# A change to a kernel

A Trainium2 kernel in raw Bass. Each change is traced through the code before it is run; then its result is given, and at the end why.

## The inputs

From the reference program:

~~~python
kernel_name = 'mk_xattn_ffn_d1_seqx_r8_d1fa62'
~~~

The reference program's inputs, by name, type and shape:

~~~text
x: float32 [32, 56, 128]
ctx_1024: float32 [32, 1500, 128]
mask_Bx1xS2_ik1: int32 [32, 1, 1500]
L0_xattn_Wq: float32 [128, 128]
L0_xattn_bq: float32 [128]
L0_xattn_Wk: float32 [128, 128]
L0_xattn_bk: float32 [128]
L0_xattn_Wv: float32 [128, 128]
L0_xattn_bv: float32 [128]
L0_xattn_Wo: float32 [128, 128]
L0_xattn_bo: float32 [128]
L0_xattn_g0: float32 [128]
L0_xattn_beta0: float32 [128]
L0_ffn_norm_weight: float32 [128]
L0_ffn_router_w: float32 [8, 128]
L0_ffn_sw1: float32 [128, 512]
L0_ffn_sb1: float32 [512]
L0_ffn_sw2: float32 [512, 128]
L0_ffn_sb2: float32 [128]
L0_ffn_ew1: float32 [8, 128, 512]
L0_ffn_eb1: float32 [8, 512]
L0_ffn_ew2: float32 [8, 512, 128]
L0_ffn_eb2: float32 [8, 128]
~~~

## The kernel

This version passes the check below.

~~~python
import concourse.bass as bass
from concourse import mybir
from contextlib import ExitStack
F32 = mybir.dt.float32
F32R = mybir.dt.float32r
BF16 = mybir.dt.bfloat16
I32 = mybir.dt.int32
ALU = mybir.AluOpType
ACT = mybir.ActivationFunctionType
AX = mybir.AxisListType
P = 128
B, SQ, D = 32, 56, 128
SK = 1500
HID = 512
NE = 8
NX = NE + 1
HALF = 64
PAIRS = B // 2
GP = 4
GROUPS = PAIRS // GP
GT = GP * 2 * SQ
PT2 = 2 * SQ
KC = (SK + P - 1) // P
KF = KC - 1
KT = SK - KF * P
SC = 3
SN = SK // SC
MC = HID // P
UNITS = NX * MC
LAG = 3
STEPS = UNITS + LAG
HR = 4
SCALE = 1.0 / float(D) ** 0.5
MASKED = -1.0e30
LN_EPS = 1e-5
RMS_EPS = 1e-8
PLAN = [(0, 3, 3), (5, 3, 3), (5, 3, 3), (5, 4, 2)]
assert sum(map(sum, PLAN)) == STEPS
FROM = [sum(map(sum, PLAN[:q])) for q in range(GP)]
EXP_AFTER = [1, 1, 1, 1]
HI0 = [2, 4]
POOL_LO = [0, 1, 3]
DVE_HI = HI0 + [FROM[q] + PLAN[q][0] + i for q in range(1, GP) for i in range(1, 4) if FROM[q] + PLAN[q][0] + i < UNITS]
def build(nc, x, ctx_in, ctxT_in, mask, mats_d, cols_d, rows_d, sw1, sw2, sb2, ew1, ew2, eb2, out):
    es = ExitStack()
    with es:
        def sb(name, shape, dt=F32):
            return es.enter_context(nc.sbuf_tensor(name, shape, dt))
        def ps(name, shape, dt=F32):
            return es.enter_context(nc.psum_tensor(name, shape, dt))
        def sem(name):
            return es.enter_context(nc.semaphore(name))
        mbias_d = nc.dram_tensor("mbias_scratch", [B, SK], BF16, kind="Internal").ap()
        comb_d = nc.dram_tensor("comb_scratch", [GROUPS, NE * GT], F32, kind="Internal").ap()
        mats = sb("mats_sb", [P, 5 * P])
        WqT_s, WkT_s, WvT_s, Wo_s, ident = (mats[:, i * P:(i + 1) * P] for i in range(5))
        rows = sb("rows_sb", [P, 3 * D])
        bo_bc, g0_bc, beta_bc = (rows[:, i * D:(i + 1) * D] for i in range(3))
        X = sb("X_sb", [P, PAIRS, D])
        ctxT = sb("ctxT_sb", [P, 2, 2, SK])
        ctxN = sb("ctxN_sb", [P, 2, 2, KC, D])
        mb = sb("mb_sb", [P, 2, SK], BF16)
        S = sb("S_sb", [P, SK])
        PT = sb("PT_sb", [P, KC, P])
        wh = sb("wh_sb", [P, NX, 2 * HID], F32R)
        wl = sb("wl_sb", [P, NX, 2 * HID], F32R)
        comb_bc = sb("comb_bc_sb", [P, NE * GT])
        qT = sb("qT_sb", [P, GP * P])
        xn0 = sb("xn0_sb", [P, GP, D])
        xn0T = sb("xn0T_sb", [P, GP * P])
        y_last = xn0T[:, :].rearrange("p (c h) -> p c h", h=HALF)
        xn = sb("xn_sb", [P, GP, D])
        xT = sb("xT_sb", [P, GT])
        xh = sb("xh_sb", [P, GT], F32R)
        xl = sb("xl_sb", [P, GT], F32R)
        Hf = sb("Hf_sb", [P, 2, GT])
        Hh = sb("Hh_sb", [P, HR, GT], F32R)
        Hl = sb("Hl_sb", [P, HR, GT], F32R)
        acc = sb("acc_sb", [P, GP, 2, HALF])
        tmp = sb("tmp_sb", [P, 2, GT])
        o1 = sb("o1_sb", [P, D])
        o1T = sb("o1T_sb", [P, P])
        a1f = sb("a1f_sb", [P, 4 * D], BF16)
        a1 = a1f[:, 0:2 * D].bitcast(F32)
        a2 = a1f[:, 2 * D:4 * D].bitcast(F32)
        Wqk = sb("Wqk_sb", [P, D])
        Wvo = sb("Wvo_sb", [P, D])
        bv_rep, bq_rep, zero_pp = (tmp[:, 0, i * D:(i + 1) * D] for i in range(3))
        bv_wo = Hf[:, 0, 0:D]
        bvo_bc = sb("bvo_bc_sb", [P, D])
        prod = sb("prod_sb", [P, 3])
        cols = sb("cols_sb", [P, 4 + NE + UNITS])
        bq_c, bk_c, bv_c, nw_c = (cols[:, i:i + 1] for i in range(4))
        rwT = cols[:, 4:4 + NE]
        b1 = cols[:, 4 + NE:4 + NE + UNITS]
        b2 = sb("b2_sb", [NE + 1, D])
        combT = sb("combT_sb", [NE + 1, GP * 2, HALF])
        combJ = sb("combJ_sb", [NE * GP, PT2])
        mi = S[:, 0:B * SK // P].bitcast(I32)
        mf = a1f[:, 0:B * SK // P]
        mneg = sb("mneg_sb", [P, GP])
        low = sb("low_sb", [PT2, NE, NE])
        st0 = sb("st0_sb", [P, GP, 6])
        mv0 = sb("mv0_sb", [P, GP, 2])
        ve0 = sb("ve0_sb", [P, GP])
        rs0 = sb("rs0_sb", [P, GP])
        cq = sb("cq_sb", [P, GP])
        pmax = sb("pmax_sb", [P, SC])
        mfull = sb("mfull_sb", [P, 1])
        mc = sb("mc_sb", [P, 1])
        scrap = sb("scrap_sb", [1, 32])
        nbias = sb("nbias_sb", [P, 1])
        rsum = sb("rsum_sb", [P, SC])
        rtot = sb("rtot_sb", [P, 1])
        rinv = sb("rinv_sb", [P, 1])
        st1 = sb("st1_sb", [P, 6])
        mv1 = sb("mv1_sb", [P, 2])
        ve1 = sb("ve1_sb", [P, 1])
        rs1 = sb("rs1_sb", [P, 1])
        st2 = sb("st2_sb", [P, 6])
        mv2 = sb("mv2_sb", [P, 2])
        ve2 = sb("ve2_sb", [P, 1])
        rs2 = sb("rs2_sb", [P, 1])
        el = sb("el_sb", [PT2, GP, NE])
        pr = sb("pr_sb", [PT2, GP, NE])
        cmpg, cmpe = (tmp[0:PT2, i, 0:GP * NE * NE].rearrange("p (g e j) -> p g e j", g=GP, e=NE) for i in range(2))
        comb = sb("comb_sb", [PT2, NE, GP])
        rank = comb[:, :, :].rearrange("p e j -> p (e j)").rearrange("p (j e) -> p j e", e=NE)
        selp = sb("selp_sb", [PT2, GP, NE])
        ssum = sb("ssum_sb", [PT2, GP])
        sden = sb("sden_sb", [PT2, GP])
        sinv = sb("sinv_sb", [PT2, GP])
        SB_ = [ps(f"S{c}_ps", [P, 512]) for c in range(SC)]
        UB = [ps(f"U{c}_ps", [P, 512]) for c in range(2)]
        YB = [ps(f"Y{c}_ps", [P, 512]) for c in range(2)]
        MB = YB[1]
        OM = ps("O_ps", [P, 512])
        OB, AB, RB = OM[:, 0:D], OM[:, D:2 * D], OM[:, 2 * D:3 * D]
        mats_in = sem("mats_in")
        rows_in = sem("rows_in")
        x_in = sem("x_in")
        b2_here = sem("b2_here")
        x1_in = sem("x1_in")
        x_rest_in = sem("x_rest_in")
        x_cleared = sem("x_cleared")
        mask_in = sem("mask_in")
        mbias_made = sem("mbias_made")
        mbias_out = sem("mbias_out")
        ctxT_here = [sem(f"ctxT_here{i}") for i in range(2)]
        ctxN_here = [sem(f"ctxN_here{i}") for i in range(2)]
        mb_here = [sem(f"mb_here{i}") for i in range(2)]
        w_here = [sem(f"w_here{i}") for i in range(3)]
        w_hi = sem("w_hi")
        w_split = sem("w_split")
        pool_init = sem("pool_init")
        dve_init = sem("dve_init")
        setup_mm = sem("setup_mm")
        setup_ev = sem("setup_ev")
        scored = sem("scored")
        masked = sem("masked")
        rsum_read = sem("rsum_read")
        shifted = sem("shifted")
        exped = sem("exped")
        p_turned = sem("p_turned")
        p_copied = sem("p_copied")
        pv_done = sem("pv_done")
        o1_made = sem("o1_made")
        o1_turned = sem("o1_turned")
        o1T_made = sem("o1T_made")
        projected = sem("projected")
        a1_made = sem("a1_made")
        xn_turned = sem("xn_turned")
        routed = sem("routed")
        comb_turned = sem("comb_turned")
        xn0_turned = sem("xn0_turned")
        xn0T_made = sem("xn0T_made")
        q_projected = sem("q_projected")
        q_made = sem("q_made")
        c_projected = sem("c_projected")
        y_turned = sem("y_turned")
        x0_stat = sem("x0_stat")
        x0_rstd = sem("x0_rstd")
        x0_norm = sem("x0_norm")
        xb_made = sem("xb_made")
        cq_made = sem("cq_made")
        a_stat = sem("a_stat")
        a_rstd = sem("a_rstd")
        x1_made = sem("x1_made")
        x1_stat = sem("x1_stat")
        x1_rstd = sem("x1_rstd")
        xn_made = sem("xn_made")
        xT_made = sem("xT_made")
        x_hi = sem("x_hi")
        x_split = sem("x_split")
        el_made = sem("el_made")
        comb_made = sem("comb_made")
        combJ_made = sem("combJ_made")
        combT_clear = sem("combT_clear")
        combT_here = sem("combT_here")
        comb_out = sem("comb_out")
        comb_here = sem("comb_here")
        comb_rest_here = sem("comb_rest_here")
        upped = sem("upped")
        relued = sem("relued")
        h_split = sem("h_split")
        h_split_pool = sem("h_split_pool")
        h_hi = sem("h_hi")
        downed = sem("downed")
        y_read = sem("y_read")
        acc_added = sem("acc_added")
        out_made = sem("out_made")
        out_sent = sem("out_sent")
        dve_step = sem("dve_step")
        def run_bodies(eng, body):
            body("first", 0)
            with eng.Fori(1, GROUPS - 1) as g:
                body("mid", g)
            body("late", GROUPS - 1)
            body("last", GROUPS)
        def has(kind, what):
            if what == "attn":
                return kind != "last"
            if what == "ffn":
                return kind != "first"
            if what == "next_q":
                return kind in ("first", "mid")
        def hi_by_dve(n):
            return n in DVE_HI
        def lo_by_pool(n):
            return n in POOL_LO
        def hi_made(f, n):
            mine = [i for i in range(UNITS) if hi_by_dve(i)]
            return h_hi, f * len(mine) + mine.index(n) + 1
        def lo_made(f, n):
            before = sum(i <= n for i in POOL_LO)
            if lo_by_pool(n):
                return h_split_pool, f * len(POOL_LO) + before
            return h_split, f * (UNITS - len(POOL_LO)) + n + 1 - before
        def weighed_at(n):
            e, late = (n - LAG + 1) // MC - 1, (n - LAG + 1) % MC
            return e if e >= 1 and late == (2 if e == 1 else 0) else 0
        def raw_weights(e):
            return comb_bc[:, (e % 3) * 2 * HID:(e % 3 + 1) * 2 * HID]
        def thirds(q):
            k = {1: 0, 2: 1, GP: 2}.get(q)
            return [] if k is None else list(range(k * NX // 3, (k + 1) * NX // 3))
        def steps_of(q):
            n, out_ = sum(map(sum, PLAN[:q])), []
            for a in PLAN[q]:
                out_.append(list(range(n, n + a)))
                n += a
            return out_
        block = es.enter_context(nc.Block())
        def pair_in(sem_list, g, q, per, ahead=0):
            q += ahead
            return sem_list[q % 2], per * (g * (GP // 2) + q // 2 + 1)
        @block.sync
        def _(sp):
            def load_weights(third):
                for e in range(third * NX // 3, (third + 1) * NX // 3):
                    s1, s2 = (sw1, sw2) if e == 0 else (ew1[e - 1], ew2[e - 1])
                    raw = raw_weights(e)
                    if e >= 3:
                        sp.wait_ge(w_split, e - 2)
                    sp.dma_start(raw[:, 0:HID], s1).then_inc(w_here[e % 3], 16)
                    sp.dma_start(raw[:, HID:2 * HID].rearrange("p (m d) -> p m d", m=MC),
                                 s2.rearrange("(m p) d -> p m d", m=MC)).then_inc(w_here[e % 3], 16)
            def load_x(g0, g1):
                sp.wait_ge(x_cleared, 2)
                for b in range(2):
                    sp.dma_start(X[b * HALF:b * HALF + SQ, g0 * GP:g1 * GP, :], xv[b][:, g0 * GP:g1 * GP, :])\
                        .then_inc(x1_in if g0 == 1 else x_rest_in, 16)
            def load_T(p, slot):
                sp.dma_start(ctxT[:, slot, :, :], ctxT_in[bass.ds(p * 2, 2), :, :].rearrange("b d k -> d b k"))\
                    .then_inc(ctxT_here[slot], 16)
            def load_mb(p, slot):
                for b in range(2):
                    sp.dma_start(mb[b * HALF:(b + 1) * HALF, slot, :],
                                 mbias_d[bass.ds(p * 2 + b, 1), :].broadcast_to([HALF, SK]))\
                        .then_inc(mb_here[slot], 16)
            def load_N(p, slot):
                src = ctx_in[bass.ds(p * 2, 2), :, :]
                sp.dma_start(ctxN[:, slot, :, 0:KF, :],
                             src[:, 0:KF * P, :].rearrange("b (k c) d -> k b c d", c=KF)).then_inc(ctxN_here[slot], 16)
                sp.dma_start(ctxN[0:KT, slot, :, KF, :],
                             src[:, KF * P:SK, :].rearrange("b k d -> k b d")).then_inc(ctxN_here[slot], 16)
            sp.dma_start(mi, mask.rearrange("b o k -> (b o k)").rearrange("(p n) -> p n", p=P)).then_inc(mask_in, 16)
            sp.dma_start(mats[:, :], mats_d).then_inc(mats_in, 16)
            sp.dma_start(cols[:, :], cols_d).then_inc(mats_in, 16)
            xv = x.rearrange("(p b) i d -> b i p d", b=2)
            ov = out.rearrange("(p b) i d -> b i p d", b=2)
            sp.wait_ge(x_cleared, 1)
            for b in range(2):
                sp.dma_start(X[b * HALF:b * HALF + SQ, 0:GP, :], xv[b][:, 0:GP, :]).then_inc(x_in, 16)
            load_T(0, 0)
            sp.wait_ge(mbias_made, 1)
            sp.dma_start(mbias_d.rearrange("b k -> (b k)").rearrange("(p n) -> p n", p=P), mf).then_inc(mbias_out, 16)
            sp.dma_start(rows[:, :], rows_d.rearrange("(o d) -> o d", o=1).broadcast_to([P, 3 * D])).then_inc(rows_in, 16)
            load_N(0, 0)
            sp.wait_ge(mbias_out, 16)
            load_mb(0, 0)
            load_T(1, 1)
            load_mb(1, 1)
            load_N(1, 1)
            def body(kind, g):
                for q in range(GP):
                    p = g * GP + q
                    more = has(kind, "attn") and not (kind == "late" and q >= 2)
                    if q == 1 and has(kind, "ffn"):
                        f = g - 1
                        sp.wait_ge(combJ_made, g)
                        sp.dma_start(comb_d[bass.ds(f, 1), :].rearrange("o (r t) -> (o r) t", t=PT2), combJ[:, :])\
                            .then_inc(comb_out, 16)
                        if kind == "mid":
                            sp.wait_ge(w_split, NX)
                        sp.wait_ge(comb_out, g * 16)
                        for part, here in ((slice(0, 2 * GT), comb_here), (slice(2 * GT, NE * GT), comb_rest_here)):
                            sp.dma_start(comb_bc[:, part], comb_d[bass.ds(f, 1), part]
                                         .broadcast_to([P, part.stop - part.start])).then_inc(here, 16)
                        sp.dma_start(combT[0:NE, :, 0:SQ], comb_d[bass.ds(f, 1), :]
                                     .rearrange("o (e c i) -> (o e) c i", e=NE, i=SQ)).then_inc(combT_here, 16)
                    if more:
                        sp.wait_ge(scored, (p + 1) * SC)
                        load_T(p + 2, q % 2)
                        sp.wait_ge(masked, (p + 1) * SC)
                        load_mb(p + 2, q % 2)
                    if kind == "first" and q == 0:
                        load_x(1, 2)
                    if kind == "first" and q < 3:
                        load_weights(q)
                    if kind == "first" and q == GP - 1:
                        sp.wait_ge(pv_done, p)
                        load_N(p + 1, (q + 1) % 2)
                    if more and not (kind == "first" and q == GP - 2):
                        sp.wait_ge(pv_done, p + 1)
                        load_N(p + 2, q % 2)
                if kind == "first":
                    load_x(2, GROUPS)
                    sp.wait_ge(combT_clear, 1)
                    sp.dma_start(b2[0:NE, :], eb2).then_inc(b2_here, 16)
                    sp.dma_start(b2[NE:NE + 1, :], sb2.rearrange("(o d) -> o d", o=1)).then_inc(b2_here, 16)
                if has(kind, "ffn"):
                    f = g - 1
                    sp.wait_ge(out_made, g + 1)
                    for b in range(2):
                        sp.dma_start(ov[b][:, bass.ds(f * GP, GP), :],
                                     X[b * HALF:b * HALF + SQ, bass.ds(f * GP, GP), :]).then_inc(out_sent, 16)
            run_bodies(sp, body)
            sp.wait_ge(out_sent, GROUPS * 32)
        def has_before(kind, q):
            return q > 0 and has(kind, "attn")
        def pair_of(t, p):
            return t[:, bass.ds(p, 1), :].rearrange("p o d -> p (o d)")
        @block.gpsimd
        def _(pool):
            pool.memset(X[:, 0:GP, :], 0.0).then_inc(x_cleared, 1)
            pool.memset(X[:, GP:PAIRS, :], 0.0).then_inc(x_cleared, 1)
            pool.memset(mneg[:, :], -0.5).then_inc(pool_init, 1)
            pool.memset(low[:, :, :], 1.0).then_inc(pool_init, 1)
            pool.wait_ge(pool_init, 2)
            pool.affine_select(out=low[:, :, :], in_=low[:, :, :], compare_op=ALU.is_ge, fill=0.0, base=-1,
                               pattern=[[1, NE], [-1, NE]], channel_multiplier=0).then_inc(pool_init, 1)
            def next_rstd(at):
                pool.wait_ge(x0_stat, at)
                pool.tensor_tensor(rs0[:, :], ve0[:, :], mneg[:, :], ALU.pow).then_inc(x0_rstd, 1)
            def next_x(g, at, pairs=range(GP)):
                pool.wait_ge(x0_norm, at)
                pool.wait_ge(rows_in, 16)
                for j in pairs:
                    xj = pair_of(X, g * GP + j)
                    pool.tensor_tensor(xj, xj, beta_bc[:, :], ALU.add).then_inc(xb_made, 1)
            next_rstd(1)
            next_x(0, 1)
            def split_lo(e):
                pool.wait_ge(w_hi, e + 1)
                pool.tensor_tensor(wl[:, e, :], raw_weights(e), wh[:, e, :].bitcast(F32), ALU.subtract)\
                    .then_inc(w_split, 1)
            def rstd1(g, q):
                p1 = g * GP + q
                pool.wait_ge(a_stat, p1)
                pool.tensor_tensor(rs1[:, :], ve1[:, :], mneg[:, 0:1], ALU.pow).then_inc(a_rstd, 1)
            def rstd2(g, q):
                p1 = g * GP + q
                pool.wait_ge(x1_stat, p1)
                pool.tensor_tensor(rs2[:, :], ve2[:, :], mneg[:, 0:1], ALU.pow).then_inc(x1_rstd, 1)
            def add_expert(g, e):
                f = g - 1
                pool.wait_ge(y_read, f * NX + e + 1)
                if e > 1:
                    pool.wait_ge(acc_added, f * (NE - 1) + e - 1)
                a = acc[:, :, :, 0:SQ].rearrange("p j b i -> p (j b) i")
                pool.tensor_tensor(a, a, tmp[:, e % 2, :].rearrange("p (c i) -> p c i", i=SQ), ALU.add)\
                    .then_inc(acc_added, 1)
            def body(kind, g):
                for q in range(GP):
                    if has_before(kind, q):
                        rstd1(g, q)
                        if kind == "first" and q == 2:
                            next_x(g + 1, g + 2)
                        if kind == "first":
                            for e in thirds(q)[0:2]:
                                split_lo(e)
                        if kind == "first" and q == 1:
                            next_rstd(g + 2)
                        rstd2(g, q)
                        if kind == "first":
                            for e in thirds(q)[2:3]:
                                split_lo(e)
                    if q == 2 and kind == "mid":
                        next_rstd(g + 2)
                    if has(kind, "ffn"):
                        for i, n in enumerate(sum(steps_of(q), [])):
                            if kind == "mid" and q == GP - 1 and i < GP:
                                next_x(g + 1, g + 2, [i])
                            if lo_by_pool(n):
                                pool.wait_ge(relued, (g - 1) * UNITS + n + 1)
                                if hi_by_dve(n):
                                    pool.wait_ge(*hi_made(g - 1, n))
                                pool.tensor_tensor(Hl[:, n % HR, :], Hf[:, n % 2, :], Hh[:, n % HR, :].bitcast(F32),
                                                   ALU.subtract).then_inc(h_split_pool, 1)
                            if 1 <= weighed_at(n) < NE:
                                add_expert(g, weighed_at(n))
                if has(kind, "attn"):
                    rstd1(g, GP)
                    rstd2(g, GP)
                if kind == "first":
                    for e in thirds(GP):
                        split_lo(e)
            run_bodies(pool, body)
        @block.tensor
        def _(pe):
            mm, tr = pe.matmul, pe.transpose
            pe.wait_ge(mats_in, 32)
            pe.wait_ge(dve_init, 3)
            mm(SB_[0][:, 0:D], WqT_s, WkT_s, start=True, stop=True).then_inc(setup_mm, 1)
            mm(UB[0][:, 0:1], WkT_s, bq_c, start=True, stop=True)
            mm(UB[0][:, 1:2], WqT_s, bk_c, start=True, stop=True)
            mm(UB[0][:, 2:3], bq_rep, bk_c, start=True, stop=True).then_inc(setup_mm, 1)
            mm(SB_[1][:, 0:D], WvT_s, Wo_s, start=True, stop=True).then_inc(setup_mm, 1)
            mm(SB_[2][:, 0:D], bv_rep, Wo_s, start=True, stop=True).then_inc(setup_mm, 1)
            def next_q(g1):
                pe.wait_ge(x0_norm, g1)
                if not isinstance(g1, int) or g1 > 2:
                    pe.wait_ge(y_read, (g1 - 3) * NX + 6)
                for j in range(GP):
                    last = tr(MB[:, j * P:(j + 1) * P], xn0[:, j, :], ident)
                last.then_inc(xn0_turned, 1)
            def next_q2(g1):
                pe.wait_ge(xn0T_made, g1)
                mm(MB[:, :], Wqk[:, :], xn0T[:, :], start=True, stop=True).then_inc(q_projected, 1)
            def next_c(g1):
                for j in range(GP):
                    last = mm(RB[:, j:j + 1], xn0T[:, j * P:(j + 1) * P], prod[:, 1:2], start=True, stop=True)
                last.then_inc(c_projected, 1)
            def scores(kind, g, q, ahead):
                qn = (q + ahead) % GP
                p = g * GP + q + ahead
                if qn == 0:
                    pe.wait_ge(q_made, g + 1 + ahead)
                pe.wait_ge(*pair_in(ctxT_here, g, q, 16, ahead))
                for c in range(SC):
                    if ahead:
                        pe.wait_ge(p_copied, (p - 1) * SC + c + 1)
                    for b in range(2):
                        last = mm(SB_[c][b * HALF:(b + 1) * HALF, 0:SN],
                                  qT[:, qn * P + b * HALF:qn * P + (b + 1) * HALF],
                                  ctxT[:, qn % 2, b, c * SN:(c + 1) * SN], start=True, stop=True)
                    last.then_inc(scored, 1)
            next_q(1)
            pe.wait_ge(setup_ev, 4)
            next_q2(1)
            next_c(1)
            scores("first", 0, 0, 0)
            def turn_p(g, q):
                p = g * GP + q
                pe.wait_ge(exped, (p + 1) * SC)
                for c in range(SC):
                    for i in range(4):
                        k = c * 4 + i
                        if k < KF:
                            last = tr(SB_[c][:, i * P:(i + 1) * P], S[:, k:KF * P:KF], ident)
                        else:
                            last = tr(SB_[c][0:KT, i * P:(i + 1) * P], S[:, KF * P:SK], ident)
                    last.then_inc(p_turned, 1)
            def route(g):
                pe.wait_ge(xT_made, g)
                for j in range(GP):
                    last = mm(MB[0:PT2, j * NE:(j + 1) * NE], xT[:, j * PT2:(j + 1) * PT2], rwT,
                              start=True, stop=True)
                last.then_inc(routed, 1)
            def step(g, n):
                f = g - 1
                if n < UNITS:
                    e, m = n // MC, n % MC
                    if n == 0:
                        pe.wait_ge(x_split, g)
                    if m == 0:
                        pe.wait_ge(w_split, e + 1)
                    if n >= 2:
                        pe.wait_ge(relued, f * UNITS + n - 1)
                    u = UB[n % 2][:, 0:GT]
                    w1 = slice(m * P, (m + 1) * P)
                    mm(u, wh[:, e, w1], xh[:, :], start=True, stop=False)
                    mm(u, wh[:, e, w1], xl[:, :], start=False, stop=False)
                    mm(u, wl[:, e, w1], xh[:, :], start=False, stop=True).then_inc(upped, 1)
                u = n - LAG
                if u >= 0:
                    e, m, r = u // MC, u % MC, u % HR
                    if m == 0 and e == 1:
                        pe.wait_ge(combJ_made, g)
                    if m == 0 and e > 1:
                        pe.wait_ge(y_read, f * NX + e - 1)
                    pe.wait_ge(*lo_made(f, u))
                    y = YB[e % 2][:, 0:GT]
                    w2 = slice(HID + m * D, HID + (m + 1) * D)
                    mm(y, wh[:, e, w2], Hh[:, r, :], start=(m == 0), stop=False)
                    mm(y, wh[:, e, w2], Hl[:, r, :], start=False, stop=False)
                    i = mm(y, wl[:, e, w2], Hh[:, r, :], start=False, stop=(m == MC - 1))
                    i.then_inc(downed, 1)
            def pv(kind, g, q):
                p, slot = g * GP + q, q % 2
                pe.wait_ge(*pair_in(ctxN_here, g, q, 32))
                if not (kind == "first" and q == 0):
                    pe.wait_ge(a1_made, p)
                if q == GP - 1 and has(kind, "next_q"):
                    pe.wait_ge(cq_made, g + 2)
                for k in range(KC):
                    if k == 8 and q == 0 and has(kind, "ffn"):
                        route(g)
                    if k == 10 and q == 0 and has(kind, "ffn"):
                        step(g, 0)
                    if k % 4 == 0:
                        pe.wait_ge(p_copied, p * SC + k // 4 + 1)
                    n = P if k < KF else KT
                    for b in range(2):
                        last = mm(OM[b * HALF:(b + 1) * HALF, 0:D], PT[0:n, k, b * HALF:(b + 1) * HALF],
                                  ctxN[0:n, slot, b, k, :], start=(k == 0), stop=(k == KC - 1))
                last.then_inc(pv_done, 1)
            def turn_o(kind, g, q):
                p1 = g * GP + q + 1
                pe.wait_ge(o1_made, p1)
                tr(AB, o1[:, :], ident).then_inc(o1_turned, 1)
            def proj(g, q):
                pe.wait_ge(o1T_made, g * GP + q + 1)
                mm(AB, o1T[:, :], Wvo[:, :], start=True, stop=True).then_inc(projected, 1)
            def turn_x(g):
                pe.wait_ge(xn_made, g * GP)
                pe.wait_ge(out_made, g)
                for j in range(GP):
                    last = tr(MB[:, j * P:(j + 1) * P], xn[:, j, :], ident)
                last.then_inc(xn_turned, 1)
            def turn_comb(g):
                pe.wait_ge(comb_made, g)
                tr(MB[0:NE * GP, 0:PT2], comb[:, :, :].rearrange("p e j -> p (e j)"), ident[0:PT2, 0:PT2])\
                    .then_inc(comb_turned, 1)
            def turn_y(g):
                pe.wait_ge(combT_here, g * 16)
                pe.wait_ge(b2_here, 32)
                pe.wait_ge(acc_added, g * (NE - 1))
                for j in range(GP):
                    y = MB[:, j * P:(j + 1) * P]
                    mm(y, combT[:, 2 * j:2 * j + 2, :].rearrange("e b i -> e (b i)"), b2[:, :],
                       start=(j == 0), stop=False)
                    mm(y, acc[:, j, :, :].rearrange("p b i -> p (b i)"), ident, start=False, stop=False)
                pe.wait_ge(y_read, g * NX)
                for j in range(GP):
                    last = mm(MB[:, j * P:(j + 1) * P], xn0T[:, j * P:(j + 1) * P], ident,
                              start=False, stop=(j == GP - 1))
                last.then_inc(y_turned, 1)
            def body(kind, g):
                attn, ffn = has(kind, "attn"), has(kind, "ffn")
                for q in range(GP):
                    sa, sb1, sb2_ = steps_of(q) if ffn else ([], [], [])
                    next_q_here = q == GP - 1 and has(kind, "next_q") and kind != "first"
                    if attn:
                        turn_p(g, q)
                    if next_q_here:
                        next_q(g + 2)
                    for i, n in enumerate(sa):
                        if i == 1 and next_q_here:
                            next_q2(g + 2)
                            pe.wait_ge(a1_made, g * GP + q)
                            next_c(g + 2)
                        if i == 3 and next_q_here:
                            pe.wait_ge(q_made, g + 2)
                        step(g, n)
                    if kind == "first" and q == GP - 1:
                        pe.wait_ge(a1_made, g * GP + q)
                        next_c(g + 2)
                    if attn and (q < GP - 1 or has(kind, "next_q")):
                        scores(kind, g, q, 1)
                    if q == 0 and ffn:
                        turn_x(g)
                    if attn:
                        pv(kind, g, q)
                    if q == 0 and ffn and not attn:
                        route(g)
                    for n in sb1:
                        if not (n == 0 and attn):
                            step(g, n)
                    if kind == "first" and q == GP - 2:
                        next_q(g + 2)
                    if attn:
                        turn_o(kind, g, q)
                    if kind == "first" and q == GP - 2:
                        next_q2(g + 2)
                    for i, n in enumerate(sb2_):
                        if q == GP - 1 and attn and i == len(sb2_) - 1:
                            proj(g, q)
                        step(g, n)
                    if q == 0 and ffn:
                        turn_comb(g)
                    if attn and not (q == GP - 1 and sb2_):
                        proj(g, q)
                if ffn:
                    turn_y(g)
            run_bodies(pe, body)
        @block.scalar
        def _(act):
            A = nc.scalar.activation
            def copy(dst, src):
                return A(dst, src, ACT.Copy)
            act.wait_ge(setup_mm, 1)
            copy(Wqk[:, :], SB_[0][:, 0:D]).then_inc(setup_ev, 1)
            act.wait_ge(setup_mm, 2)
            copy(prod[:, :], UB[0][:, 0:3]).then_inc(setup_ev, 1)
            act.wait_ge(setup_mm, 3)
            copy(Wvo[:, :], SB_[1][:, 0:D]).then_inc(setup_ev, 1)
            act.wait_ge(setup_mm, 4)
            copy(bv_wo, SB_[2][:, 0:D]).then_inc(setup_ev, 1)
            def take_q(g1):
                act.wait_ge(xn0_turned, g1)
                copy(xn0T[:, :], MB[:, :]).then_inc(xn0T_made, 1)
            def take_q2(g1):
                act.wait_ge(q_projected, g1)
                A(qT[:, :], MB[:, :], ACT.Identity, bias=prod[:, 0:1]).then_inc(q_made, 1)
            act.wait_ge(setup_ev, 4)
            take_q(1)
            take_q2(1)
            def split_hi(e):
                act.wait_ge(w_here[e % 3], 32 * (e // 3 + 1))
                copy(wh[:, e, :], raw_weights(e)).then_inc(w_hi, 1)
            def exp_chunk(p, c):
                if c == 0:
                    act.wait_ge(shifted, p + 1)
                    if not (isinstance(p, int) and p == 0):
                        act.wait_ge(rsum_read, p)
                s = S[:, c * SN:(c + 1) * SN]
                A(s, s, ACT.Exp, bias=nbias[:, 0:1], scale=SCALE, accum_out=rsum[:, c:c + 1]).then_inc(exped, 1)
            def copy_p(kind, g, q, c):
                p = g * GP + q
                act.wait_ge(p_turned, p * SC + c + 1)
                if not (kind == "first" and q == 0):
                    act.wait_ge(pv_done, p)
                if c < SC - 1:
                    copy(PT[:, c * 4:(c + 1) * 4, :].rearrange("p k t -> p (k t)"), SB_[c][:, :]).then_inc(p_copied, 1)
                else:
                    copy(PT[:, c * 4:KF, :].rearrange("p k t -> p (k t)"), SB_[c][:, 0:(KF - c * 4) * P])
                    copy(PT[0:KT, KF, :], SB_[c][0:KT, (KF - c * 4) * P:(KC - c * 4) * P]).then_inc(p_copied, 1)
            def take_o(g, q):
                act.wait_ge(o1_turned, g * GP + q + 1)
                copy(o1T[:, :], AB).then_inc(o1T_made, 1)
            def take_x(g):
                act.wait_ge(xn_turned, g)
                A(xT[:, :].rearrange("p (c i) -> p c i", i=SQ),
                  MB[:, :].rearrange("p (c h) -> p c h", h=HALF)[:, :, 0:SQ], ACT.Copy, scale=nw_c)\
                    .then_inc(xT_made, 1)
                act.wait_ge(xT_made, g)
                copy(xh[:, :], xT[:, :]).then_inc(x_hi, 1)
            def take_logits(g):
                act.wait_ge(routed, g)
                A(el[:, :, :].rearrange("p j e -> p (j e)"), MB[0:PT2, 0:GP * NE], ACT.Exp, scale=-1.0).then_inc(el_made, 1)
            def relu(g, n):
                f, r = g - 1, n % HR
                if n < UNITS:
                    act.wait_ge(upped, f * UNITS + n + 1)
                    if n >= 2:
                        act.wait_ge(*lo_made(f, n - 2))
                    if n >= HR:
                        act.wait_ge(downed, f * UNITS + n - HR + 1)
                    u = UB[n % 2][:, 0:GT]
                    if not hi_by_dve(n):
                        A(Hh[:, r, :], u, ACT.Relu, bias=b1[:, n:n + 1])
                    A(Hf[:, n % 2, :], u, ACT.Relu, bias=b1[:, n:n + 1]).then_inc(relued, 1)
                if n - LAG == MC - 1:
                    act.wait_ge(downed, f * UNITS + MC)
                    copy(acc[:, :, :, 0:SQ].rearrange("p j b i -> p (j b) i"),
                         YB[0][:, 0:GT].rearrange("p (c i) -> p c i", i=SQ)).then_inc(y_read, 1)
            for c in range(SC):
                exp_chunk(0, c)
            def body(kind, g):
                attn, ffn = has(kind, "attn"), has(kind, "ffn")
                for q in range(GP):
                    sa, sb1, sb2_ = steps_of(q) if ffn else ([], [], [])
                    next_q_here = q == GP - 1 and has(kind, "next_q") and kind != "first"
                    chunks = list(range(SC)) if attn and (q < GP - 1 or has(kind, "next_q")) else []
                    if attn:
                        for c in range(SC):
                            copy_p(kind, g, q, c)
                    if next_q_here:
                        take_q(g + 2)
                    for i, n in enumerate(sa):
                        if i == 1 and next_q_here:
                            take_q2(g + 2)
                        relu(g, n)
                    if kind == "first" and q < 3:
                        for e in thirds(q):
                            split_hi(e)
                    if ffn and q == 0:
                        take_x(g)
                        take_logits(g)
                    for i, n in enumerate(sb1):
                        relu(g, n)
                        if i >= EXP_AFTER[q] and chunks:
                            exp_chunk(g * GP + q + 1, chunks.pop(0))
                    if not ffn:
                        for c in chunks:
                            exp_chunk(g * GP + q + 1, c)
                        chunks = []
                    if kind == "first" and q == GP - 2:
                        take_q(g + 2)
                    if attn:
                        take_o(g, q)
                    if kind == "first" and q == GP - 2:
                        take_q2(g + 2)
                    if kind == "first" and q == GP - 1:
                        for e in thirds(GP):
                            split_hi(e)
                    for i, n in enumerate(sb2_, len(sb1)):
                        relu(g, n)
                        if i >= EXP_AFTER[q] and chunks:
                            exp_chunk(g * GP + q + 1, chunks.pop(0))
            run_bodies(act, body)
        @block.vector
        def _(dve):
            V = nc.vector
            made, before = [0], [0]
            stood = [0]
            def stand(sem, value):
                dve.wait_ge(sem, value)
                if not isinstance(value, int):
                    V.memset(scrap[:, stood[0]:stood[0] + 1], 0.0)
                    stood[0] += 1
            def own(ins, wait=dve.wait_ge):
                ins.then_inc(dve_step, 1)
                made[0] += 1
                wait(dve_step, before[0] + made[0])
            dve.wait_ge(mask_in, 16)
            V.tensor_scalar(mf, mi, 0.0, MASKED, ALU.is_equal, ALU.mult).then_inc(mbias_made, 1)
            V.memset(zero_pp, 0.0).then_inc(dve_init, 1)
            V.memset(acc[:, :, :, :], 0.0).then_inc(out_made, 1)
            V.memset(combT[:, :, :], 1.0).then_inc(combT_clear, 1)
            dve.wait_ge(mats_in, 32)
            dve.wait_ge(dve_init, 1)
            V.tensor_scalar(bv_rep, zero_pp, bv_c, None, ALU.add).then_inc(dve_init, 1)
            V.tensor_scalar(bq_rep, zero_pp, bq_c, None, ALU.add).then_inc(dve_init, 1)
            def x0_stats(g):
                for j in range(GP):
                    i = V.bn_stats(st0[:, j, :], pair_of(X, g * GP + j))
                own(i, wait=stand)
                for j in range(GP):
                    i = V.bn_aggr(mv0[:, j, :], st0[:, j, :])
                own(i)
                V.tensor_scalar(ve0[:, :], mv0[:, :, 1], LN_EPS, None, ALU.add).then_inc(x0_stat, 1)
            def x0_normalise(g):
                dve.wait_ge(x0_rstd, g + 1)
                for j in range(GP):
                    i = V.tensor_scalar(xn0[:, j, :], pair_of(X, g * GP + j), mv0[:, j, 0:1], rs0[:, j:j + 1],
                                        ALU.subtract, ALU.mult)
                i.then_inc(x0_norm, 1)
            def take_c(g1):
                dve.wait_ge(c_projected, g1)
                V.tensor_scalar(cq[:, :], RB[:, 0:GP], prod[:, 2:3], None, ALU.add).then_inc(cq_made, 1)
            dve.wait_ge(x_in, 32)
            x0_stats(0)
            x0_normalise(0)
            def mask_chunk(g, q, ahead, c):
                p, slot = g * GP + q + ahead, (q + ahead) % 2
                if c == 0:
                    dve.wait_ge(*pair_in(mb_here, g, q, 32, ahead))
                    if ahead:
                        dve.wait_ge(p_turned, p * SC)
                stand(scored, p * SC + c + 1)
                V.tensor_tensor_reduce(out=S[:, c * SN:(c + 1) * SN], in0=SB_[c][:, 0:SN],
                                       in1=mb[:, slot, c * SN:(c + 1) * SN], scale=1.0, scalar=-3.0e38,
                                       op0=ALU.add, op1=ALU.max, accum_out=pmax[:, c:c + 1]).then_inc(masked, 1)
            def shift(g, q, ahead):
                p, qn = g * GP + q + ahead, (q + ahead) % GP
                dve.wait_ge(masked, (p + 1) * SC)
                own(V.tensor_reduce(mfull[:, :], pmax[:, :], AX.X, ALU.max))
                if qn == 0:
                    dve.wait_ge(cq_made, g + 1 + ahead)
                own(V.tensor_scalar(mc[:, :], mfull[:, :], cq[:, qn:qn + 1], None, ALU.add))
                V.tensor_scalar(nbias[:, :], cq[:, qn:qn + 1], mc[:, 0:1], SCALE, ALU.subtract, ALU.mult)\
                    .then_inc(shifted, 1)
            def sum_rows(g, q):
                dve.wait_ge(exped, (g * GP + q + 1) * SC)
                V.tensor_reduce(rtot[:, :], rsum[:, :], AX.X, ALU.add).then_inc(rsum_read, 1)
                dve.wait_ge(rsum_read, g * GP + q + 1)
                own(V.reciprocal(rinv[:, :], rtot[:, :]))
            def make_o1(g, q):
                dve.wait_ge(pv_done, g * GP + q + 1)
                V.tensor_scalar(o1[:, :], OB, rinv[:, 0:1], None, ALU.mult).then_inc(o1_made, 1)
            def tail1(g, q):
                p1 = g * GP + q
                dve.wait_ge(projected, p1)
                V.tensor_tensor(a1, AB, bvo_bc[:, :], ALU.add).then_inc(a1_made, 1)
                dve.wait_ge(a1_made, p1)
                own(V.bn_stats(st1[:, :], a1), wait=stand)
                own(V.bn_aggr(mv1[:, :], st1[:, :]))
                V.tensor_scalar(ve1[:, :], mv1[:, 1:2], LN_EPS, None, ALU.add).then_inc(a_stat, 1)
                own(V.scalar_tensor_tensor(out=a2, in0=a1, scalar=mv1[:, 0:1], in1=g0_bc, op0=ALU.subtract, op1=ALU.mult))
            def tail2(g, q):
                p1 = g * GP + q
                dve.wait_ge(a_rstd, p1)
                dve.wait_ge(xb_made, p1)
                V.scalar_tensor_tensor(out=pair_of(X, p1 - 1), in0=a2, scalar=rs1[:, 0:1], in1=pair_of(X, p1 - 1),
                                       op0=ALU.mult, op1=ALU.add).then_inc(x1_made, 1)
                stand(x1_made, p1)
                own(V.bn_stats(st2[:, :], pair_of(X, p1 - 1)), wait=stand)
                own(V.bn_aggr(mv2[:, :], st2[:, :]))
                V.tensor_scalar(ve2[:, :], mv2[:, 1:2], 1.0 + RMS_EPS, LN_EPS * RMS_EPS, ALU.mult, ALU.add)\
                    .then_inc(x1_stat, 1)
            def tail3(g, q):
                p1 = g * GP + q
                dve.wait_ge(x1_rstd, p1)
                V.tensor_scalar(xn[:, (q - 1) % GP, :], pair_of(X, p1 - 1), mv2[:, 0:1], rs2[:, 0:1],
                                ALU.subtract, ALU.mult).then_inc(xn_made, 1)
            def split_x(g):
                dve.wait_ge(x_hi, g)
                V.tensor_tensor(xl[:, :], xT[:, :], xh[:, :].bitcast(F32), ALU.subtract).then_inc(x_split, 1)
            def combine1(g):
                dve.wait_ge(el_made, g)
                own(V.tensor_scalar(el[:, :, :], el[:, :, :], 1.0, None, ALU.add))
                own(V.reciprocal(pr[:, :, :], el[:, :, :]))
                for j in range(GP):
                    pj = pr[:, j, :].rearrange("p (o e) -> p o e", o=1).broadcast_to([PT2, NE, NE])
                    pe_ = pr[:, j, :].rearrange("p (e o) -> p e o", o=1).broadcast_to([PT2, NE, NE])
                    V.tensor_tensor(cmpg[:, j, :, :], pj, pe_, ALU.is_gt)
                    i = V.tensor_tensor(cmpe[:, j, :, :], pj, pe_, ALU.is_equal)
                own(i)
            def combine2(g):
                dve.wait_ge(pool_init, 3)
                lower = low[:, :, :].rearrange("p (o e) j -> p o e j", o=1).broadcast_to([PT2, GP, NE, NE])
                own(V.tensor_tensor(cmpe, cmpe, lower, ALU.mult))
                own(V.tensor_tensor(cmpg, cmpg, cmpe, ALU.add))
                own(V.tensor_reduce(rank, cmpg, AX.X, ALU.add))
            def combine3(g):
                own(V.scalar_tensor_tensor(out=selp[:, :, :], in0=rank, scalar=1.5, in1=pr[:, :, :],
                                           op0=ALU.is_lt, op1=ALU.mult))
                own(V.tensor_reduce(ssum[:, :], selp[:, :, :], AX.X, ALU.add))
                own(V.tensor_scalar(sden[:, :], ssum[:, :], 1e-6, None, ALU.add))
                own(V.reciprocal(sinv[:, :], sden[:, :]))
                for j in range(GP):
                    i = V.tensor_scalar(comb[:, :, j], selp[:, j, :], sinv[:, j:j + 1], None, ALU.mult)
                i.then_inc(comb_made, 1)
            def take_comb(g):
                dve.wait_ge(comb_turned, g)
                V.tensor_copy(combJ[:, :], MB[0:GP * NE, 0:PT2]).then_inc(combJ_made, 1)
            def split_h(g, n):
                f, r = g - 1, n % HR
                if n < UNITS and (hi_by_dve(n) or not lo_by_pool(n)):
                    dve.wait_ge(relued, f * UNITS + n + 1)
                    if hi_by_dve(n):
                        V.tensor_copy(Hh[:, r, :], Hf[:, n % 2, :]).then_inc(h_hi, 1)
                    if not lo_by_pool(n):
                        if hi_by_dve(n):
                            dve.wait_ge(*hi_made(f, n))
                        V.tensor_tensor(Hl[:, r, :], Hf[:, n % 2, :], Hh[:, r, :].bitcast(F32), ALU.subtract)\
                            .then_inc(h_split, 1)
                e = weighed_at(n)
                if e:
                    if e == 1:
                        dve.wait_ge(comb_here, 16 * g)
                    if e == 3:
                        dve.wait_ge(comb_rest_here, 16 * g)
                    if 3 <= e < NE:
                        dve.wait_ge(acc_added, f * (NE - 1) + e - 2)
                    dve.wait_ge(downed, f * UNITS + (e + 1) * MC)
                    w = comb_bc[:, (e - 1) * GT:e * GT]
                    if e < NE:
                        V.tensor_tensor(tmp[:, e % 2, :], YB[e % 2][:, 0:GT], w, ALU.mult).then_inc(y_read, 1)
                    else:
                        V.tensor_tensor(y_last[:, :, 0:SQ], YB[e % 2][:, 0:GT].rearrange("p (c i) -> p c i", i=SQ),
                                        w.rearrange("p (c i) -> p c i", i=SQ), ALU.mult).then_inc(y_read, 1)
            def finish(g):
                dve.wait_ge(y_turned, g)
                xg = X[:, bass.ds((g - 1) * GP, GP), :].rearrange("p j d -> p (j d)")
                V.tensor_tensor(xg, MB[:, :], xg, ALU.add).then_inc(out_made, 1)
            take_c(1)
            for c in range(SC):
                mask_chunk(0, 0, 0, c)
            shift(0, 0, 0)
            dve.wait_ge(setup_ev, 4)
            dve.wait_ge(rows_in, 16)
            V.tensor_tensor(bvo_bc[:, :], bv_wo, bo_bc, ALU.add).then_inc(dve_init, 1)
            dve.wait_ge(dve_init, 4)
            def body(kind, g):
                attn, ffn = has(kind, "attn"), has(kind, "ffn")
                for q in range(GP):
                    sa, sb1, sb2_ = steps_of(q) if ffn else ([], [], [])
                    scores_here = attn and (q < GP - 1 or has(kind, "next_q"))
                    back = []
                    if has_before(kind, q):
                        back = [lambda: tail1(g, q), lambda: tail2(g, q), lambda: tail3(g, q)]
                    if attn:
                        sum_rows(g, q)
                    if back:
                        back.pop(0)()
                    if kind == "first" and q == 2:
                        x0_normalise(g + 1)
                    for i, n in enumerate(sa):
                        split_h(g, n)
                        if back:
                            back.pop(0)()
                        if i == 1 and q == GP - 1 and has(kind, "next_q"):
                            take_c(g + 2)
                    while ffn and back:
                        back.pop(0)()
                    if not sa and q == GP - 1 and has(kind, "next_q"):
                        take_c(g + 2)
                    if scores_here:
                        for c in range(SC):
                            mask_chunk(g, q, 1, c)
                        shift(g, q, 1)
                    if q == 0 and ffn:
                        split_x(g)
                    if attn:
                        make_o1(g, q)
                    if kind == "first" and q == 1:
                        dve.wait_ge(x1_in, 32)
                        x0_stats(g + 1)
                    for d in back:
                        d()
                    for i, n in enumerate(sb1 + sb2_):
                        if q == 0 and i < 3:
                            (combine1, combine2, combine3)[i](g)
                        split_h(g, n)
                        if q == 1 and i == 3 and has(kind, "next_q"):
                            dve.wait_ge(x_rest_in, 32)
                            x0_stats(g + 1)
                        if q == 2 and i == 1 and has(kind, "next_q"):
                            x0_normalise(g + 1)
                    if q == 0 and ffn:
                        take_comb(g)
                if attn:
                    tail1(g, GP)
                    tail2(g, GP)
                if ffn:
                    finish(g)
                if attn:
                    tail3(g, GP)
            body("first", 0)
            straight = made[0]
            with dve.Fori(1, GROUPS - 1) as g:
                before[0] = (g - 1) * OWN_MID
                body("mid", g)
            assert made[0] - straight == OWN_MID, made[0] - straight
            before[0] = (GROUPS - 3) * OWN_MID
            body("late", GROUPS - 1)
            body("last", GROUPS)
OWN_MID = 44
_INS = ['x', 'ctx_1024', 'ctxT', 'mask_Bx1xS2_ik1', 'mats', 'cols', 'rows', 'L0_ffn_sw1', 'L0_ffn_sw2',
        'L0_ffn_sb2', 'L0_ffn_ew1', 'L0_ffn_ew2', 'L0_ffn_eb2']
def kernel(**inputs):
    import numpy as np
    import concourse.bacc as bacc
    from concourse.bass_utils import run_bass_kernel_spmd
    a = {k: np.asarray(v) for k, v in inputs.items()}
    a['ctxT'] = a['ctx_1024'].transpose(0, 2, 1)
    a['mats'] = np.concatenate([a['L0_xattn_Wq'].T, a['L0_xattn_Wk'].T, a['L0_xattn_Wv'].T, a['L0_xattn_Wo'],
                                np.eye(P, dtype=np.float32)], axis=1)
    a['cols'] = np.concatenate([a['L0_xattn_bq'][:, None], a['L0_xattn_bk'][:, None], a['L0_xattn_bv'][:, None],
                                a['L0_ffn_norm_weight'][:, None], a['L0_ffn_router_w'].T,
                                a['L0_ffn_sb1'].reshape(MC, P).T, a['L0_ffn_eb1'].reshape(NE * MC, P).T], axis=1)
    a['rows'] = np.concatenate([a['L0_xattn_bo'], a['L0_xattn_g0'], a['L0_xattn_beta0']])
    nc = bacc.Bacc("TRN2", target_bir_lowering=False, num_devices=1)
    arrays, args = {}, []
    for name in _INS:
        v = np.ascontiguousarray(a[name])
        arrays[f"in_{name}_dram"] = v
        args.append(nc.dram_tensor(f"in_{name}_dram", v.shape, mybir.dt.from_np(v.dtype), kind="ExternalInput").ap())
    out = nc.dram_tensor("out_dram", (B, SQ, D), F32, kind="ExternalOutput").ap()
    build(nc, *args, out)
    r = run_bass_kernel_spmd(nc, [arrays], core_ids=[0])
    return r.results[0]["out_dram"]
~~~

## The check

Each version is built for the chip and then run in the instruction-level simulator with its race detector on. The run must end, and the outputs must be finite and agree with the reference within bounds. A version can fail by a data race, a semaphore race, a deadlock, NaN or inf, wrong values, a read of memory that it has not written, or a refusal by the build. The simulator fills memory that was never written with NaN and refuses most reads of bytes that still belong to an earlier tile.

## Change 1, to the kernel above

~~~diff
--- before.py
+++ after.py
@@ -34,7 +34,7 @@
 MASKED = -1.0e30
 LN_EPS = 1e-5
 RMS_EPS = 1e-8
-PLAN = [(0, 3, 3), (5, 3, 3), (5, 3, 3), (5, 4, 2)]
+PLAN = [(0, 3, 4), (5, 3, 3), (5, 3, 3), (4, 4, 2)]
 assert sum(map(sum, PLAN)) == STEPS
 FROM = [sum(map(sum, PLAN[:q])) for q in range(GP)]
 EXP_AFTER = [1, 1, 1, 1]
~~~

### Trace

1. The diff has one hunk, which changes `PLAN`. Entry q=0 goes from (0,3,3) to (0,3,4), and entry q=3 goes from (5,4,2) to (4,4,2). Through `steps_of`, `FROM` and `DVE_HI` this moves FFN steps between quarters on PE, ACT and DVE. It touches UB[0..1], YB[0..1] (with `MB = YB[1]`), Hh/Hl/Hf, acc, and the semaphores relued, downed, h_split, h_hi, y_read and q_made.

2. Totals: UNITS = 9*4 = 36 and STEPS = 39. The new sums are 7+11+11+10 = 39, so the assert holds. `FROM` goes from [0,6,17,28] to [0,7,18,29]. `DVE_HI` becomes 2,4, 13,14,15, 24,25,26, 34,35. That is ten units, as before, and `hi_made` recomputes its counts from the same list.

3. Does OWN_MID = 44 still hold? The `own` calls sit in the tails, `shift`, `sum_rows`, `x0_stats` and combine1..3. Combine runs for i<3 of seven steps, `x0_stats` runs at q=1, i=3, and all three back items are emitted whatever the length of `sa`. The count is untouched.

4. Quarter q=0 now runs n=0..6. Does the extra step, n=6, hit MB before `turn_comb`? Its down unit is u=3, e=0, which is YB[0]. Unit u=4 (e=1, YB[1]) falls at n=7 in q=1 and is guarded by `pe.wait_ge(combJ_made, g)`. ACT's `relu(g,6)` now copies YB[0] to acc in q=0. It waits `downed, f*UNITS + MC`, a PE count that lies after the previous `turn_y` in PE order, and matmuls complete in order. So the old acc readers are finished.

5. Could the moved step 6 hang? It needs `lo_made(f,3)`, which Pool makes after relued 4; `relu(g,6)` needs lo of unit 4, which DVE makes before `take_comb`. No wait in that chain points forward. The exp chunks pop at i=1,2 in sb1 and at i=3 in sb2_, so all three are still issued.

6. Quarter q=3 of a mid trip: `sa` is now n=29,30,31,32, where it was 28..32. Three index tests are keyed to it: `i == 1` for `next_q2`/`take_q2`/`take_c`, and `i == 3` for `pe.wait_ge(q_made, g + 2)`. All four indices exist, so no call is dropped. The remaining question is whether the q_made wait still precedes the first YB[1] write.

7. Take g=1, f=0. In PE order: `next_q(3)` transposes into MB; i=0 is step 29 (u=26, e=6, YB[0]); at i=1, `next_q2(3)` does `mm(MB[:, :], Wqk..., xn0T...)`, then `next_c(3)`, then step 30 (u=27, YB[0]). At i=2 comes step 31: u=28, e=28//4=7, m=0, so `y = YB[7 % 2]` is MB, with start=True. The wait on q_made only comes at i=3, before step 32. Under the old plan n=31 was i=3, so the wait stood directly before this write. Now it comes one step late.

8. Does some other wait order ACT's read? `take_q2` reads `MB[:, :]` into qT and then increments q_made. On ACT it sits at i=1, before relu(30) and after relu(29). Step 31's waits are: relued >= n-1 = 30, which relu(29) satisfies, before `take_q2`; y_read >= f*NX+6, which means DVE has read expert 5; and `lo_made(f,28)`, a DVE split of unit 28 from the previous quarter. w_split was met long before (step 31 has m=3 anyway). None of these follows `take_q2`.

9. Could DVE carry the order indirectly? Its increments for expert 5 (n=26) and unit 28 (n=28) both come before its own q=3 work, so neither implies that qT was filled. PE's program order covers only its own write of q_projected. The read by ACT and the matmul of u=28 therefore have no happens-before path. They touch the same bank, quadrants and columns 0..447. The Trainium skill's PSUM page says the hardware does not arbitrate a TensorE write against a ScalarE read of one bank × quadrant; it raises a collision, and semaphores must guard it.

10. Remaining places: `next_q` waits y_read to (g-1)*9+6, and before it PE has issued downs only up to u=25 (e=6, YB[0]), so expert 5's result in MB is already read. `y_last` overwrites xn0T at n=38, after downed 36, which is later in PE order than `next_c`. Late and last trips have no next_q, so only mid trips are exposed.

11. Forecast: the build should succeed and the semaphore graph should complete. In the first mid trip, unit 28's matmul into YB[1] is unordered with `take_q2` reading MB. Simulated timing may let ACT win, with finite correct values, but the race detector should report the missing order. A data race is the first failure.

Verdict before the run: it fails with a data race (chance of passing: 4 in 100).

### Result

The version failed with a data race.

~~~text
PsumBankConflict: PSUM bank conflict (core 0): Activation READ(Y1_ps) and the earlier PE WRITE(Y1_ps) both use PSUM bank 6, partitions 0-31, and nothing orders them: the earlier instruction is PE instruction #551 and engine Activation is only synchronized with PE instructions through #535.
Prior Instruction I-1562 :  PE Matmult out=[dt.float32@Y1_ps_set:[[512, 128], [1, 448]]] in=[dt.float32r@Hh_sb_set:[[1792, 128], [1, 448]], dt.float32r@wl_sb_set+7680:[[9216, 128], [1, 128]]] start_tensor_calc=False stop_tensor_calc=False tile_size=(128, 128) tile_position=(0, 0)  update:S[downed]++1
Current Instruction I-3080 : ACT Activation wait:S[q_projected]>=R[Activation_tmp_3066] out=[dt.float32@qT_sb_set:[[512, 128], [1, 512]]] in=[dt.float32@Y1_ps_set:[[512, 128], [1, 512]], dt.float32@prod_sb_set:[[3, 128], [1, 1]], 1, 0] func=ActivationFunctionType.Identity  update:S[q_made]++1
~~~

## Trying a fix

Step 7 found this: PE #551 with `wl_sb_set+7680` is expert 7, m=0 (7*1024+512), unit 28 writing `Y1_ps`, while `take_q2` reads it and Activation knows PE only through #535. The `q_made` wait must precede step 31, now i=2.

~~~diff
--- before.py
+++ after.py
@@ -582,5 +582,5 @@
                             pe.wait_ge(a1_made, g * GP + q)
                             next_c(g + 2)
-                        if i == 3 and next_q_here:
+                        if i == 2 and next_q_here:
                             pe.wait_ge(q_made, g + 2)
                         step(g, n)
~~~

The wait now stands directly before step 31, so unit 28 follows the read of `MB` that increments `q_made`. No cycle appears: `take_q2` precedes `relu(30)` and needs only `next_q2`, already issued by PE, plus the work for `relu(29)`. Semaphore counts and `OWN_MID` stay as they were. The remaining risk is a second fault hidden by this one, for instance around step 6 in q=0, where the waits also appear to hold. Chance of passing: 93 in 100.

The patched version passed the check.

The run confirms that waiting for `q_made` before step 31 clears the conflict and that no second fault showed in the simulator; the patched version was not run on a chip. The patch cures the fault and keeps the whole new `PLAN`. It gives up only the overlap of step 31 with `take_q2`, which the passing kernel did not have either. The index stays a literal, tied to this table.

## Why change 1 failed

The deciding rule is in the Trainium skill's PSUM page and in the message: a TensorE write and a ScalarE read of one bank and quadrant must be ordered by a semaphore. In the passing kernel `sa` is 28..32, so `i == 3` was step 31 and the wait stood before the write. A chip could be harmed too, depending on timing: by a collision with wrong data, or by `start=True` overwriting the query before ACT copies it.

The trace in hindsight. Step 7 decided it; steps 8 and 9, which ruled out other orderings, hold as well. A count in step 6 is off: four index tests are keyed to `sa`, not three, namely `i == 1` on PE, ACT and DVE, and `i == 3` on PE. Step 11 left open that ACT might win in simulated time; the message lists the PE write as the earlier of the two. The doubts closed in steps 3 to 5 are borne out by the patched version, which keeps the same `PLAN` and passed, with step 6 in q=0 and `OWN_MID` at 44.

To carry over. When a schedule table moves steps between phases, list every wait placed by position within a phase, such as `i == 3`, and recompute which step it now precedes against the first reuse of the buffer it protects, here a PSUM bank.
